# A change to a kernel

A Trainium2 kernel in raw Bass. Each change is traced through the code before it is run; then its result is given, and at the end why.

## The inputs

The reference program's inputs, by name, type and shape:

~~~text
x: float32 [6250, 128]
src: int32 [200000]
dst: int32 [200000]
edge_attr_64: float32 [200000, 64]
edge_type_8: int32 [200000]
edge_weight: float32 [200000]
L0_gnn_W: float32 [128, 128]
L0_gnn_b: float32 [128]
L1_gnn_node_proj_w: float32 [128, 128]
L1_gnn_node_proj_b: float32 [128]
L1_gnn_edge_W: float32 [2, 8, 128, 128]
L1_gnn_edge_b: float32 [2, 8, 128]
L1_gnn_gru_wih: float32 [2, 384, 128]
L1_gnn_gru_whh: float32 [2, 384, 128]
L1_gnn_gru_bih: float32 [2, 384]
L1_gnn_gru_bhh: float32 [2, 384]
L1_gnn_out_w: float32 [128, 128]
L1_gnn_out_b: float32 [128]
L2_gnn_W: float32 [8, 128, 16]
L2_gnn_a: float32 [8, 32, 1]
L2_gnn_ln_gamma: float32 [128]
L2_gnn_ln_beta: float32 [128]
L3_gnn_global_state: float32 [64]
L3_gnn_Wm1: float32 [128, 256]
L3_gnn_bm1: float32 [128]
L3_gnn_Wm2: float32 [128, 128]
L3_gnn_bm2: float32 [128]
L3_gnn_Wu1: float32 [128, 320]
L3_gnn_bu1: float32 [128]
L3_gnn_Wu2: float32 [128, 128]
L3_gnn_bu2: float32 [128]
L3_gnn_ln_g: float32 [128]
L3_gnn_ln_b: float32 [128]
~~~

## The kernel

This version passes the check below. Parts that the changes do not touch are left out, as marked.

~~~python
from contextlib import ExitStack
import concourse.bass as bass
from concourse import mybir
F32 = mybir.dt.float32
BF16 = mybir.dt.bfloat16
I32 = mybir.dt.int32
U8 = mybir.dt.uint8
U32 = mybir.dt.uint32
ALU = mybir.AluOpType
ACT = mybir.ActivationFunctionType
AX = mybir.AxisListType.X
ds = bass.ds
# ... lines 13 to 19 left out
TC = 7
# ... lines 21 to 25 left out
SL = 4
# ... lines 27 to 44 left out
BK = 2 * NT
# ... lines 46 to 56 left out
TB_I = 7
# ... lines 58 to 65 left out
class Chain:
    def __init__(self, eng, sem, per_turn=0, turn=0):
        self.eng, self.sem, self.n, self.base = eng, sem, 0, turn * per_turn
    def step(self, ins):
        ins.then_inc(self.sem, 1)
        self.n += 1
        self.eng.wait_ge(self.sem, self.base + self.n)
def passed(eng, tick):
    eng.sem_inc(tick, 1)
def over(ap, n):
    return ap.unsqueeze(2).to_broadcast([ap.shape[0], ap.shape[1], n])
def rows(ap, n):
    return ap.unsqueeze(1).to_broadcast([ap.shape[0], n, ap.shape[1]])
def build(nc, x, xT, src, dst, edge_type, edge_weight, edge_attr, wpack, mats, rowpack, colpack, out):
    V = nc.vector
# ... lines 81 to 111 left out
    def sems(prefix, names):
        made = [nc.alloc_semaphore(name=f"{prefix}_{n}") for n in names.split()]
        in_stage.extend(made)
        return made
# ... lines 116 to 119 left out
    with ExitStack() as whole:
# ... lines 121 to 152 left out
        S = sb(whole, "S", [P, NT, 2 * H])
# ... lines 154 to 282 left out
        def norm(dve, own, r, st, var_ready, rooted, turn, n, k, out):
# ... lines 284 to 288 left out
            for t in range(TC):
                ins = V.bn_stats(per_tile[:, t, :], r3[:, t, :])
            own.step(ins)
            if not isinstance(turn, int):
                passed(dve, tick)
            for t in range(TC):
                ins = V.bn_aggr(mean_var[:, t, :], per_tile[:, t, :])
            own.step(ins)
# ... lines 297 to 301 left out
            for t in range(TC):
                ins = V.tensor_scalar(o3[:, t, :], r3[:, t, :], mean_var[:, t, 0:1], st[:, 8 * TC + t:8 * TC + t + 1],
                                      ALU.subtract, ALU.mult)
            return ins
# ... lines 306 to 421 left out
                        for c in range(c0, c1):
                            if c >= 2:
                                pe.wait_ge(taken, c - 1)
                            times(pe, hp[:, c % 2], HB[:, c * CW:(c + 1) * CW], w0[:]).then_inc(product, 1)
                    x_times_w(0, 1)
                    pe.wait_ge(mins, 1)
                    pe.transpose(tps[:, 0, :], mm_[:, 0, :], ident[:])
                    pe.transpose(tps[:, 1, :], mm_[:, 1, :], ident[:]).then_inc(turned, 1)
                    pe.wait_ge(nwin, 1)
                    pe.matmul(cps[0:NG, 0:1], upto[0:NG, 0:NG], gm[0:NG, 2:3], start=True, stop=True).then_inc(cums, 1)
                    x_times_w(1, 3)
                    pe.wait_ge(sels, 1)
                    for k in range(KT):
                        mm = pe.matmul(ips[:, k, :], sel[0:NG, k * P:(k + 1) * P], vals[0:NG, :], start=True, stop=True)
                    mm.then_inc(itp, 1)
                    x_times_w(3, 4)
                    pe.wait_ge(lastm, 1)
                    pe.transpose(lps[:], last, ident[:]).then_inc(lastt, 1)
                    pe.wait_ge(tcol, 1)
                    pe.transpose(lps[0:1, 0:NCH], tt[0:NCH, 1:2], ident[0:NCH, 0:NCH])
                    pe.transpose(lps[0:1, NCH:2 * NCH], tt[0:NCH, 2:3], ident[0:NCH, 0:NCH]).then_inc(trow, 1)
                    x_times_w(4, NCH)
                @block.sync
                def _(sp):
                    sp.wait_ge(table, 1)
                    sp.dma_start(items_d.rearrange("(k p) c -> p k c", p=P), itI[:]).then_inc(stored, 16)
                    sp.wait_ge(stored, 16)
        first.close()
        RECS = X[:, 0:5 * NTP * NT // 2].bitcast(BF16).rearrange("p (f b) -> p f b", f=5)
        with ExitStack() as ctx:
            ctx.callback(end_stage)
            itm = sb(ctx, "prep_itm", [P, SL, 4], I32)
            kk = sb(ctx, "prep_kk", [P, 2, GC])
            off = sb(ctx, "prep_off", [P, 2, GC], I32)
            at = sb(ctx, "prep_at", [P, 2, GC, 2], BF16)
            dg = sb(ctx, "prep_dg", [P, GC], I32)
            kg = sb(ctx, "prep_kg", [P, GC])
            wm = sb(ctx, "prep_wm", [P, 2, 4, GC], BF16)
            w2 = sb(ctx, "prep_w2", [P, 2, 3, GC, 2], BF16)
            fld = sb(ctx, "prep_fld", [P, 2, 2, GC])
            key2 = sb(ctx, "prep_key2", [P, GC, 2], BF16)
            win = sb(ctx, "prep_win", [P, GC], I32)
            twin = sb(ctx, "prep_twin", [P, GC, GC])
            lower = sb(ctx, "prep_lower", [P, GC, GC])
            within = sb(ctx, "prep_within", [P, 2, GC])
            rank = sb(ctx, "prep_rank", [P, GC])
            rank2 = sb(ctx, "prep_rank2", [P, GC, 2], BF16)
            pfx = sb(ctx, "prep_pfx", [P, BK], BF16)
            prod = sb(ctx, "prep_prod", [P, GC, BK], BF16)
            RK = sb(ctx, "prep_RK", [P, NG * GC])
            cnt = sb(ctx, "prep_cnt", [P, NT * NT], BF16)
            OJ = sb(ctx, "prep_OJ", [P, 2, GC, BK], BF16)
            OJF = sb(ctx, "prep_OJF", [P, 2, GC, 5, BK], BF16)
            OHr = sb(ctx, "prep_OHr", [P, 2, GC, P], BF16)
            OHd = sb(ctx, "prep_OHd", [P, 2, GC, P], BF16)
            iob = sb(ctx, "prep_iob", [P, P], BF16)
            flag = sb(ctx, "prep_flag", [1, 1])
            tmore = sb(ctx, "prep_tmore", [1, NCH + 1])
            zero = sb(ctx, "prep_zero", [P, P], BF16)
            attrs = wt_early[:, 0:2 * GC // 2 * P].rearrange("p (b q n) -> p b q n", b=2, n=P)
            terms = wt_early[:, 2 * GC // 2 * P:][:, 0:GC * D]
            spare_rows = wt_early[:, 0:NG * GC]
            SIF = OHr[:].rearrange("p a c n -> p (a c n)").bitcast(F32)[:, 0:NG * GC]
            SI = OHd[:].rearrange("p a c n -> p (a c n)").bitcast(I32)[:, 0:NG * GC]
            ET_STEPS = [(0, 2), (2, 4), (4, 6), (6, GC // 2)]
            PS = ps(ctx, "prep_PS", [P, 8, 512])
            tbank = [PS[:, 2, :], PS[:, 7, :]]
            prefix, total = PS[:, 0, 0:BK], PS[:, 1, 0:BK]
            tps = PS[:, 2, 0:NT * 4].rearrange("p (t w) -> p t w", w=4)
            over_all = PS[0:1, 7, 0:1]
            placed = [PS[:, 3 + b, 0:5 * BK] for b in range(2)]
            dps = [PS[0:4, 5 + b, 0:P] for b in range(2)]
            TQ = 4
            NTQ = -(-NT // TQ)
            TB = OJF[:].rearrange("p a c f b -> p (a c f b)")[0:NT, 0:NTP * 2 * P].rearrange("p (i f n) -> p i f n", f=2, n=P)
            item_ready = sems("prep", " ".join(f"item_ready{s}" for s in range(SL)))
            zeroed, posted, hotd, hot_key, scaled, wdone, prefix_ready, prefix_free, hot_rank, place_ready, place_free = sems(
                "prep", "zeroed posted hotd hot_key scaled wdone prefix_ready prefix_free hot_rank place_ready place_free")
            product, done, chain, final, turned, dsq, rooted, tidy, scaled_rows, filled, copied, cleared, over_ready = sems(
                "prep", "product done chain final turned dsq rooted tidy scaled_rows filled copied cleared over_ready")
# ... lines 502 to 507 stand in the diff
            STEPS = KEY_STEPS + RANK_STEPS + ADD_STEPS
            with nc.Block() as block:
                @block.sync
                def _(sp):
                    n = sp.value_load(turns_to[0:1, NCH:NCH + 1], min_val=1, max_val=KCAP // SL)
                    sp.wait_ge(zeroed, 1)
                    def group(s):
                        passed(sp, tick)
                        return sp.value_load(itm[0:1, s % SL, 2:3], min_val=0, max_val=NG - 1)
                    def store_terms(k, s, h):
                        cols = (GC - 6) if h == 0 else 6
                        sp.wait_ge(term_taken, k * 4 + 2 * h + 12)
                        sp.wait_ge(terms_out[h], k * 16 + 48)
                        sp.dma_start(et_d[:, ds(group(s) * GC + h * (GC - 6), cols), :].rearrange("p c f -> p (c f)"),
                                     terms[:, h * (GC - 6) * D:(h * (GC - 6) + cols) * D]).then_inc(terms_out[h], 16)
                    def turn(i, begun):
                        for s in range(SL):
                            k = i * SL + s
                            sp.wait_ge(done, k + 1)
                            sp.dma_start(itm[:, s, :], items_d[ds(k, 1), :].to_broadcast([P, 4])
                                         ).then_inc(item_ready[s], 16)
                            if begun or s >= 2:
                                store_terms(k - 2, s - 2, 1)
                            sp.wait_ge(item_ready[s], i * 16 + 16)
                            sp.dma_start(attrs[:, s % 2].rearrange("p q n -> p (q n)"),
                                         edge_attr[ds(group(s), 1)].rearrange("a p n -> (a p) n")).then_inc(attr_in[s % 2], 16)
                            if begun or s >= 1:
                                store_terms(k - 1, s - 1, 0)
                    turn(0, False)
                    with sp.Fori(1, n) as i:
                        turn(i, True)
                    store_terms(n * SL - 2, SL - 2, 1)
                    store_terms(n * SL - 1, SL - 1, 0)
                    store_terms(n * SL - 1, SL - 1, 1)
                    for h in range(2):
                        sp.wait_ge(terms_out[h], n * (16 * SL) + 48)
                    sp.wait_ge(final, 1)
                    sp.dma_start(tf_d, RECS[:, 0:2, :]).then_inc(ends_out, 16)
                    sp.wait_ge(si_ready, 1)
                    sp.dma_start(si_d, SI).then_inc(slots_out, 16)
                    sp.wait_ge(cleaned, 1)
                    sp.dma_start(rec_d, RECS[:, 0:2, :]).then_inc(slots_out, 16)
                    cut = [0, 5, 10, NTQ]
                    for q0, q1 in zip(cut, cut[1:]):
                        sp.wait_ge(copied, q1)
                        t0, t1 = q0 * TQ, q1 * TQ
                        if q1 == NTQ:
                            sp.wait_ge(cleared, 1)
                            t1 = NTP
                        for f in range(2):
                            sp.dma_start(slot_d[t0:t1, f].rearrange("i j r -> j i r"), TB[:, t0:t1, f, :]).then_inc(slots_out, 16)
                    sp.wait_ge(slots_out, 8 * 16)
                @block.gpsimd
                def _(pool):
# ... lines 562 to 567 stand in the diff
                            pool.wait_ge(item_ready[s], i * 16 + 16)
                            passed(pool, tick)
                            g = pool.value_load(itm[0:1, s, 2:3], min_val=0, max_val=NG - 1)
# ... lines 571 to 576 stand in the diff
                            nc.gpsimd.tensor_copy(dg[:], dstI[:, ds(g * GC, GC)])
                            nc.gpsimd.tensor_copy(kg[:], KEY0[:, ds(g * GC, GC)]).then_inc(taken, 1)
                            pool.wait_ge(taken, k + 1)
                            passed(pool, tick)
                            nc.gpsimd.tensor_scalar(off[:, par], dg[:], itm[:, s, 0:1], None, ALU.subtract)
                            nc.gpsimd.tensor_scalar(kk[:, par], kg[:], itm[:, s, 3:4], None, ALU.subtract)
                            nc.gpsimd.tensor_scalar(at[:, par], over(dg[:], 2), itm[:, s, 0:1], None, ALU.subtract)
                            nc.gpsimd.tensor_copy(fld[:, par], fg[:, 0:2, :])
                            nc.gpsimd.tensor_copy(w2[:, par].rearrange("p f c a -> p (f c) a"),
                                                  over(FLD[:, ds(g, 1), 2:5, :].rearrange("p g f c -> p (g f c)"), 2))
# ... lines 587 to 592 stand in the diff
                @block.scalar
                def _(act):
                    act.wait_ge(zeroed, 1)
                    act.wait_ge(fields_blank, 1)
                    def take_terms(k, h):
                        act.wait_ge(terms_out[h], k * 16 + 48)
                        for st in (2 * h, 2 * h + 1):
                            a, b = ET_STEPS[st]
                            act.wait_ge(term_ready, k * 4 + st + 1)
                            act.copy(terms[:, a * 2 * D:b * 2 * D], tbank[st % 2][:, 0:(b - a) * 2 * D]).then_inc(term_taken, 1)
                    n = act.value_load(turns_to[0:1, NCH:NCH + 1], min_val=1, max_val=KCAP // SL)
                    with act.Fori(0, n) as i:
                        for s in range(SL):
                            k, par = i * SL + s, s % 2
                            act.wait_ge(posted, k + 1)
                            act.wait_ge(hot_key, k + 3)
                            act.wait_ge(place_ready, k + 1)
                            for c in range(GC):
                                for f in range(2):
                                    ins = act.activation(OJF[:, par, c, f, :], OJ[:, par, c, :], ACT.Copy,
                                                         scale=fld[:, par, f, c:c + 1])
                                if c == 4:
                                    take_terms(k, 0)
                            ins.then_inc(scaled, 1)
                            take_terms(k, 1)
                    act.wait_ge(term_taken, n * (4 * SL) + 10)
                    passed(act, tick)
                    act.sem_inc(terms_done, 1)
                    for q in range(NTQ):
                        t0, t1 = q * TQ, min((q + 1) * TQ, NT)
                        act.wait_ge(filled, q + 1)
                        act.copy(TB[:, t0:t1].rearrange("j i f r -> j (i f r)"),
                                 PS[0:NT, 3 + q % 2 * 2:5 + q % 2 * 2].rearrange("p b n -> p (b n)")[:, 0:(t1 - t0) * 2 * P]
                                 ).then_inc(copied, 1)
                        if q == 0:
                            act.wait_ge(dsq, 1)
                            act.activation(dinv[:], dinv[:], ACT.Sqrt).then_inc(rooted, 1)
                @block.vector
                def _(dve):
                    own = Chain(dve, begun)
                    own.step(V.memset(itm[:], 0))
                    own.step(V.memset(acc[0:4, :], 0.0))
                    own.step(V.memset(OJ[:], 0.0))
                    own.step(V.memset(cnt[:], 0.0))
# ... lines 637 to 642 stand in the diff
                    own.step(V.memset(zero[:], 0.0))
                    dve.sem_inc(zeroed, 1)
                    dve.sem_inc(term_taken, 10)
                    for h in range(2):
                        dve.sem_inc(terms_out[h], 48)
                    dve.sem_inc(done, 2)
# ... lines 649 to 654 stand in the diff
                    def pairs(a2, n):
                        return a2.unsqueeze(2).to_broadcast([P, GC, n // 2, 2])
                    def halves(t):
                        return t.rearrange("p c (h a) -> p c h a", a=2)
                    def same_rows(b, n):
                        return b.rearrange("p (h a) -> p h a", a=2).unsqueeze(1).to_broadcast([P, GC, n // 2, 2])
                    def key_hot(k, s, own):
                        par = s % 2
                        n0 = own.n
                        dve.wait_ge(posted, k + 1)
                        dve.wait_ge(hot_key, k + 2)
                        own.step(V.tensor_single_scalar(win[:], off[:, par], 7, op=ALU.arith_shift_right))
                        own.step(V.scalar_tensor_tensor(out=key2[:], in0=over(win[:], 2), scalar=MISS, in1=over(kk[:, par], 2),
# ... lines 668 to 673 stand in the diff
                                                 op=ALU.is_equal))
                        own.step(V.tensor_tensor(out=twin[:], in0=twin[:], in1=lower[:], op=ALU.mult))
                        own.step(V.tensor_reduce(within[:, par], twin[:], AX, ALU.add))
                        own.step(V.scalar_tensor_tensor(out=within[:, par], in0=win[:], scalar=0.0, in1=within[:, par],
                                                        op0=ALU.is_equal, op1=ALU.mult))
                        assert own.n - n0 == KEY_STEPS
                    def places(s):
                        passed(dve, tick)
                        return (dve.value_load(itm[0:1, s, 2:3], min_val=0, max_val=NG - 1),
                                dve.value_load(itm[0:1, s, 3:4], min_val=0, max_val=(NT - 2) * NT),
                                dve.value_load(itm[0:1, s, 1:2], min_val=0, max_val=N - 1))
                    def rank_hot(k, s, own, at_):
                        par = s % 2
                        n0 = own.n
                        g, b0, _ = at_
                        dve.wait_ge(prefix_ready, k + 2)
                        own.step(V.tensor_scalar(cnt[:, ds(b0, BK)], total, 256.0, None, ALU.min))
                        own.step(V.tensor_copy(pfx[:], prefix))
                        dve.sem_inc(prefix_free, 1)
                        dve.wait_ge(hot_key, k + 3)
                        own.step(V.tensor_tensor(out=halves(prod[:]), in0=halves(OJ[:, par]), in1=same_rows(pfx[:], BK),
                                                 op=ALU.mult))
                        own.step(V.tensor_tensor(out=prod[:, :, 0:48], in0=prod[:, :, 0:48], in1=prod[:, :, 50:BK], op=ALU.add))
                        own.step(V.tensor_tensor(out=prod[:, :, 0:24], in0=prod[:, :, 0:24], in1=prod[:, :, 26:50], op=ALU.add))
                        own.step(V.tensor_reduce(rank[:], prod[:, :, 0:26], AX, ALU.add))
                        own.step(V.tensor_tensor(out=rank2[:], in0=over(rank[:], 2), in1=over(within[:, par], 2), op=ALU.add))
                        V.tensor_tensor(out=halves(OHr[:, par]), in0=pairs(rank2[:], P), in1=same_rows(iob[:], P),
                                        op=ALU.is_equal).then_inc(hot_rank, 1)
                        rk = RK[:, ds(g * GC, GC)]
                        own.step(V.tensor_tensor(out=rk, in0=rk, in1=rank2[:, :, 0], op=ALU.max))
                        dve.wait_ge(hot_rank, k + 2)
                        assert own.n - n0 == RANK_STEPS
                    def rec_add(k, s, own, at_):
                        par = s % 2
                        n0 = own.n
                        _, b0, col = at_
                        dve.wait_ge(place_ready, k + 3)
                        rec = RECS[:, :, ds(b0, BK)]
                        own.step(V.tensor_tensor(out=rec, in0=rec, in1=placed[par].rearrange("p (f b) -> p f b", f=5), op=ALU.add))
                        dve.sem_inc(place_free, 1)
                        dve.wait_ge(product, k + 3)
                        own.step(V.tensor_tensor(out=acc[0:4, ds(col, P)], in0=acc[0:4, ds(col, P)], in1=dps[par], op=ALU.add))
                        dve.sem_inc(done, 1)
                        assert own.n - n0 == ADD_STEPS
                    def weigh_keys(k, s):
# ... lines 719 to 728 stand in the diff
                        V.tensor_tensor(out=halves(OHd[:, par]), in0=pairs(at[:, par], P), in1=same_rows(iob[:], P),
                                        op=ALU.is_equal).then_inc(hotd, 1)
                    n = dve.value_load(turns_to[0:1, NCH:NCH + 1], min_val=1, max_val=KCAP // SL)
                    with dve.Fori(0, n) as i:
                        own = Chain(dve, chain)
                        own.base = i * (SL * STEPS)
                        last = places(SL - 2)
                        for s in range(SL):
                            k = i * SL + s
                            now = places((s - 1) % SL)
                            key_hot(k, s, own)
                            rank_hot(k - 1, (s - 1) % SL, own, now)
                            rec_add(k - 2, (s - 2) % SL, own, last)
                            last = now
                            weigh_keys(k, s)
                            window_hot(k, s)
                        assert own.n == SL * STEPS
                        passed(dve, tick)
                    own = Chain(dve, chain)
                    own.base = n * (SL * STEPS)
                    last, now = places(SL - 2), places(SL - 1)
                    rank_hot(n * SL - 1, SL - 1, own, now)
                    rec_add(n * SL - 2, SL - 2, own, last)
                    rec_add(n * SL - 1, SL - 1, own, now)
                    dve.sem_inc(final, 1)
                    own = Chain(dve, tidy)
                    dve.wait_ge(ends_out, 16)
                    high = OJF[:].rearrange("p a c f b -> p (a c f b)")[:, 0:2 * NTP * NT].rearrange("p (f b) -> p f b", f=2)
                    own.step(V.scalar_tensor_tensor(out=RECS[:, 0, :], in0=RECS[:, 0, :], scalar=-1.0, in1=RECS[:, 0, :],
                                                    op0=ALU.mult, op1=ALU.max))
                    own.step(V.tensor_scalar(high, RECS[:, 0:2, :], float(P) + 0.5, float(P), ALU.is_ge, ALU.mult))
                    own.step(V.tensor_tensor(out=RECS[:, 0:2, :], in0=RECS[:, 0:2, :], in1=high, op=ALU.subtract))
                    dve.sem_inc(cleaned, 1)
                    dve.wait_ge(turned, 1)
                    own.step(V.tensor_reduce(deg[:, 0, :], tps[:, :, 0:3], AX, ALU.add))
                    own.step(V.tensor_scalar(deg[:, 0, :], deg[:, 0, :], 1.0, None, ALU.add))
                    own.step(V.tensor_copy(deg[:, 1, :], tps[:, :, 3]))
                    own.step(V.tensor_scalar(dinv[:], deg[:, 0, :], 1e-30, None, ALU.max))
                    own.step(V.reciprocal(dinv[:], dinv[:]))
                    dve.sem_inc(dsq, 1)
                    own.step(V.tensor_reduce(nsum[:], RK[:], AX, ALU.max))
                    own.step(V.tensor_scalar(nsum[:], nsum[:], float(P), None, ALU.is_ge))
                    dve.sem_inc(over_ready, 1)
                    own.step(V.tensor_single_scalar(SI, dstI[:], 7, op=ALU.arith_shift_right))
                    own.step(V.scalar_tensor_tensor(out=SIF, in0=SI, scalar=float(P - 1), in1=RK[:], op0=ALU.mult, op1=ALU.add))
                    own.step(V.scalar_tensor_tensor(out=SIF, in0=SIF, scalar=float(NT), in1=KEY0[:], op0=ALU.mult, op1=ALU.add))
                    own.step(V.tensor_scalar(SI, RK[:], float(P), 1e7, ALU.is_ge, ALU.mult))
                    own.step(V.tensor_tensor(out=SIF, in0=SIF, in1=SI, op=ALU.max))
                    dve.wait_ge(spares, 1)
                    own.step(V.tensor_tensor(out=SI, in0=SIF, in1=spare_rows, op=ALU.min))
                    dve.sem_inc(si_ready, 1)
                    dve.wait_ge(rooted, 1)
                    own.step(V.scalar_tensor_tensor(out=dinv[:], in0=deg[:, 0, :], scalar=0.0, in1=dinv[:],
                                                    op0=ALU.is_gt, op1=ALU.mult))
                    for c in range(NCH):
                        hb = tiles3(HB[:, c * CW:(c + 1) * CW])
                        V.tensor_tensor(out=hb, in0=hb, in1=over(dinv[:, c * TC:(c + 1) * TC], D),
                                        op=ALU.mult).then_inc(scaled_rows, 1)
                    own.step(V.tensor_scalar(KEY0[:], dstI[:], float(FAR), None, ALU.subtract))
                    own.step(V.scalar_tensor_tensor(out=KEY0[:], in0=RK[:], scalar=float(P), in1=KEY0[:],
                                                    op0=ALU.is_ge, op1=ALU.mult))
                    own.step(V.tensor_scalar(d2I, KEY0[:], float(FAR), None, ALU.add))
                    dve.wait_ge(copied, NTQ)
                    V.memset(TB[:, NT:NTP], 0.0).then_inc(cleared, 1)
                    own.step(V.tensor_scalar(cntinv[:], deg[:, 1, :], 1.0, None, ALU.max))
                    own.step(V.reciprocal(cntinv[:], cntinv[:]))
                    own.step(V.tensor_scalar(has[:], deg[:, 1, :], 0.0, None, ALU.is_gt))
                    dve.wait_ge(totalled, 1)
                    own.step(V.tensor_scalar(flag[:], over_all, 0.0, None, ALU.is_gt))
                    own.step(V.tensor_scalar(tmore[:], turns_to[:, 0:NCH + 1], float(SL // FS), None, ALU.mult))
                    own.step(V.tensor_scalar(tmore[:], tmore[:], flag[:, 0:1], None, ALU.mult))
                    own.step(V.tensor_scalar(tmore[:, NCH:], tmore[:, NCH:], 1.0, None, ALU.max))
                    own.step(V.tensor_copy(turns_o[:], tmore[:]))
                @block.tensor
                def _(pe):
                    def ranks(i, s):
                        k, par = i * SL + s, s % 2
                        pe.wait_ge(item_ready[s], i * 16 + 16)
                        passed(pe, tick)
                        b0 = pe.value_load(itm[0:1, s, 3:4], min_val=0, max_val=(NT - 2) * NT)
                        pe.wait_ge(hot_key, k + 3)
                        pe.wait_ge(prefix_free, k + 1)
                        held = cnt[:, ds(b0, BK)]
                        pe.matmul(prefix, identb[:], held, start=True, stop=False)
                        for c in range(GC):
                            pe.matmul(prefix, trib[:], OJ[:, par, c, :], start=False, stop=c == GC - 1)
                        pe.matmul(total, identb[:], held, start=True, stop=False)
                        for c in range(GC):
                            mm = pe.matmul(total, onesb[:], OJ[:, par, c, :], start=False, stop=c == GC - 1)
                        mm.then_inc(prefix_ready, 1)
                    def place(k, s):
                        par = s % 2
# ... lines 821 to 826 stand in the diff
                                           start=c == 0, stop=c == GC - 1)
                        mm.then_inc(place_ready, 1)
                    def degrees(k, s):
                        par = s % 2
                        pe.wait_ge(hotd, k + 3)
                        pe.wait_ge(done, k + 3)
                        for c in range(GC):
                            mm = pe.matmul(dps[par], wm[:, par, :, c], OHd[:, par, c, :], start=c == 0, stop=c == GC - 1)
                        mm.then_inc(product, 1)
                    def edge_terms(i, s, h):
                        k = i * SL + s
                        if h == 0:
                            pe.wait_ge(attr_in[s % 2], i * (16 * SL // 2) + s // 2 * 16 + 16)
                        for st in (2 * h, 2 * h + 1):
                            pe.wait_ge(term_taken, k * 4 + st + 9)
                            a, b = ET_STEPS[st]
                            for q in range(a, b):
                                mm = pe.matmul(tbank[st % 2][:, (q - a) * 2 * D:(q - a + 1) * 2 * D], attrs[:, s % 2, q, :],
                                               W(W_M1E, 2), start=True, stop=True)
                            mm.then_inc(term_ready, 1)
                    pe.wait_ge(zeroed, 1)
                    pe.wait_ge(fields_blank, 1)
                    pe.matmul(prefix, zero[:], zero[:, 0:BK], start=True, stop=True)
                    pe.matmul(total, zero[:], zero[:, 0:BK], start=True, stop=True).then_inc(prefix_ready, 1)
                    pe.matmul(placed[0], zero[:], OJF[:, 0, 0].rearrange("p f b -> p (f b)"), start=True, stop=True
                              ).then_inc(place_ready, 1)
                    for b in range(2):
                        pe.matmul(dps[b], zero[:, 0:4], zero[:], start=True, stop=True).then_inc(product, 1)
                    n = pe.value_load(turns_to[0:1, NCH:NCH + 1], min_val=1, max_val=KCAP // SL)
                    with pe.Fori(0, n) as i:
                        for s in range(SL):
                            k = i * SL + s
                            edge_terms(i, s, 0)
                            ranks(i, s)
                            place(k - 1, (s - 1) % SL)
                            edge_terms(i, s, 1)
                            degrees(k, s)
                    place(n * SL - 1, SL - 1)
                    pe.wait_ge(final, 1)
                    pe.wait_ge(terms_done, 1)
                    for t in range(NT):
                        mm = pe.transpose(tps[:, t, :], acc[0:4, t * P:(t + 1) * P], ident[0:4, 0:4])
                    mm.then_inc(turned, 1)
                    pe.wait_ge(cleaned, 1)
                    for q in range(NTQ):
                        if q >= 2:
                            pe.wait_ge(copied, q - 1)
                        for i in range(q * TQ, min((q + 1) * TQ, NT)):
                            b, a = 3 + q % 2 * 2 + (i - q * TQ) // 2, (i - q * TQ) % 2 * 2 * P
                            for f in range(2):
                                mm = pe.matmul(PS[0:NT, b, a + f * P:a + f * P + P], RECS[:, f, i * NT:(i + 1) * NT], identb[:],
                                               start=True, stop=True)
                        mm.then_inc(filled, 1)
                    pe.wait_ge(over_ready, 1)
                    pe.matmul(over_all, nsum[:], ones[:, 0:1], start=True, stop=True).then_inc(totalled, 1)
        parts.close()
        with ExitStack() as ctx:
            ctx.callback(end_stage)
            TF = sb(ctx, "ty_TF", [P, 2, NTP * NT], BF16)
            work = sb(ctx, "ty_work", [P, 6 * NP * TBC], BF16)
            POH = work[:, 0:2 * NP * TBC].rearrange("p (b a n) -> p b a n", b=2, a=NP)
            FP = work[:, 2 * NP * TBC:].rearrange("p (b n a f) -> p b n a f", b=2, a=NP, f=2)
            TB = work[0:QC, 0:NT * P].rearrange("q (i n) -> q i n", n=P)
            rt = acc[:, 14 * TBC:(14 + NP) * TBC].rearrange("p (a n) -> p a n", a=NP)
            rk = acc[:, 10 * TBC:11 * TBC]
            rk2 = sb(ctx, "ty_rk2", [P, TBC, 2], BF16)
            RH = sb(ctx, "ty_RH", [P, 2, TBC, CAP], BF16)
            iob = sb(ctx, "ty_iob", [P, P], BF16)
            srcT = sb(ctx, "ty_srcT", [P, NT, NP, QP], BF16)
            recV = sb(ctx, "ty_recV", [P, NT, NP, QP], BF16)
            C = acc[:, 0:NT * NT]
            cj = acc[:, 7 * TBC:8 * TBC]
            c1, c2 = (acc[:, (k + 8) * TBC:(k + 9) * TBC] for k in range(2))
            m = sb(ctx, "ty_m", [P, OVK, NT])
            mI = sb(ctx, "ty_mI", [P, OVK, NT], I32)
            fI = sb(ctx, "ty_fI", [P, OVK, NT], I32)
            ovf = sb(ctx, "ty_ovf", [P, OVK, NT, 4], BF16)
            cnt = sb(ctx, "ty_cnt", [P, 2, NT])
            cntb = sb(ctx, "ty_cntb", [P, NT], BF16)
            sl2 = sb(ctx, "ty_sl2", [P, OVK, NT, 2], BF16)
# ... lines 907 to 919 left out
            with nc.Block() as block:
# ... lines 921 to 936 left out
                def _(act):
                    for b in range(NT // TB_I):
                        act.wait_ge(placed, b + 1)
                        for h, (lo, hi) in enumerate(((0, HALF), (HALF, TB_I))):
                            at = PS[:, 4 + 2 * (b % 2) + h, 0:(hi - lo) * QP * 8].rearrange("p (i q a f) -> p i a q f", q=QP, a=NP, f=2)
                            for i in range(hi - lo):
                                act.activation(srcT[:, b * TB_I + lo + i], at[:, i, :, :, 0], ACT.Abs)
                                ins = act.copy(recV[:, b * TB_I + lo + i], at[:, i, :, :, 1])
                        ins.then_inc(taken, 1)
# ... lines 946 to 950 left out
                def _(dve):
# ... lines 952 to 958 left out
                    def fields(b):
# ... lines 960 to 971 left out
                        own.step(V.tensor_tensor(out=FP[:, par, :, :, 1], in0=over(TF[:, 1, at], NP), in1=oh.rearrange("p a n -> p n a"),
                                                 op=ALU.mult))
                    def ranks(b):
# ... lines 975 to 978 left out
                        own.step(V.tensor_copy(rk2[:], over(rk, 2)))
# ... lines 980 to 999 left out
                    for k in range(OVK):
                        own.step(V.tensor_reduce(m[:, k], Cv, AX, ALU.max))
                        own.step(V.tensor_tensor(out=acc[:, NT * NT:2 * NT * NT].rearrange("p (i j) -> p i j", j=NT), in0=Cv,
                                                 in1=over(m[:, k], NT), op=ALU.not_equal))
# ... lines 1004 to 1025 left out
                    for k in range(OVK):
                        own.step(V.tensor_scalar(sl2[:, k], over(cnt[:, 1], 2), float(k), None, ALU.add))
# ... lines 1028 to 1106 left out
        def aggregate(name, table, index, stage, rest=None, attr=False, sl=SL, typed=None, over_only=False):
            to = turns_t if typed is not None else turns_o if rest or over_only else turns_to[:, (sl // SL - 1) * (NCH + 1):(sl // SL) * (NCH + 1)]
            weighted, factored = rest == "weights", rest == "factors"
            with ExitStack() as ctx:
# ... lines 1111 to 1153 left out
                with nc.Block() as block:
# ... lines 1155 to 1228 left out
                    def _(dve):
# ... lines 1230 to 1245 left out
                        def items(i):
# ... lines 1247 to 1251 left out
                            def one_hot(s):
# ... lines 1253 to 1255 left out
                                for a in range(2):
                                    oh = V.scalar_tensor_tensor(
                                        out=OH[:, s % 2, :, a * HP:(a + 1) * HP], in0=over(dst_of[:, ds(g[s] * GC, GC)], HP),
                                        scalar=itm[:, s, 0:1], in1=rows(count[:, a, :], GC), op0=ALU.subtract, op1=ALU.is_equal)
                                if weighted:
                                    own.step(oh)
                                    oh = V.tensor_tensor(out=OH[:, s % 2], in0=OH[:, s % 2],
                                                         in1=over(wgt[:, ds(g[s] * GC, GC)], P), op=ALU.mult)
                                oh.then_inc(oh_ready, 1)
                            def own_part(s, h=0):
                                if factored:
                                    dve.wait_ge(gathered[s][0], i * 16 * GC + 16 * GC)
                                    dve.wait_ge(ex_in[s], i * 32 + 32)
                                    V.tensor_tensor(out=G[:, s].rearrange("p c (h j) -> p (c h) j", h=H),
                                                    in0=G[:, s].rearrange("p c (h j) -> p (c h) j", h=H),
                                                    in1=over(exs[:, s], HD),
# ... lines 1272 to 1283 left out
                            for s in range(sl):
                                k = i * sl + s
                                if typed is not None:
                                    for t in range(T):
# ... lines 1288 to 1290 left out
                                        V.scalar_tensor_tensor(out=OT[:, t % 2], in0=over(typ[:, ds(g[s] * GC, GC)], P), scalar=float(t),
# ... lines 1292 to 1382 left out
        def block_pass(name, recd=None):
            gcn, edge_own = name == "gcn", name == "mpnn"
            with ExitStack() as ctx:
# ... lines 1386 to 1416 left out
                with nc.Block() as block:
# ... lines 1418 to 1476 left out
                    def _(dve):
# ... lines 1478 to 1483 left out
                        if not gcn and not edge_own:
# ... lines 1485 to 1487 left out
                            for c in range(NCH):
                                hb = HB[:, c * CW:(c + 1) * CW].rearrange("p (q j) -> p q j", j=HD)
                                V.tensor_tensor(out=hb, in0=hb, in1=over(denf[:, c * TC * H:(c + 1) * TC * H], HD),
# ... lines 1491 to 1507 left out
                        def target_hot(n, v):
# ... lines 1509 to 1511 left out
                            V.tensor_tensor(out=hd[:, par, 0:nb], in0=over(recd[:, ds(n * (2 * NT) + (ip * NT + at), nb)], P),
                                            in1=rows(iota1[:], nb), op=ALU.is_equal).then_inc(hotD, 1)
                        def weigh(n, v):
# ... lines 1515 to 1527 left out
                            elif gcn:
                                if nb > 12:
                                    V.tensor_scalar(msg[:, par, 12], odd, recw[:, ds(n * (2 * NT) + (ip * NT + at + 12), 1)], None, ALU.mult)
                                V.tensor_tensor(out=msg[:, par, 0:12], in0=gp[par],
                                                in1=over(recw[:, ds(n * (2 * NT) + (ip * NT + at), 12)], P),
                                                op=ALU.mult).then_inc(weighed, 1)
                            else:
                                if nb > 12:
                                    V.tensor_tensor(out=msg[:, par, 12].rearrange("p (h j) -> p h j", h=H),
                                                    in0=odd.rearrange("p (h j) -> p h j", h=H), in1=over(exr[:, ip, at + 12], HD), op=ALU.mult)
                                V.tensor_tensor(out=msg[:, par, 0:12].rearrange("p b (h j) -> p (b h) j", h=H),
                                                in0=gp[par].rearrange("p b (h j) -> p (b h) j", h=H),
                                                in1=over(exr[:, ip, at:at + 12].rearrange("p b h -> p (b h)"), HD),
# ... lines 1541 to 1628 left out
        def typed_pass(name, l):
            with ExitStack() as ctx:
# ... lines 1631 to 1662 left out
                with nc.Block() as block:
# ... lines 1664 to 1718 left out
                    def _(dve):
# ... lines 1720 to 1732 left out
                        own.step(V.tensor_copy(recv2[:], over(recv, 2)))
# ... lines 1734 to 1924 left out
        def gcn_end(ctx, name, PS, buf, st, acc_ready, done):
# ... lines 1926 to 1932 left out
            class GcnEnd(Stage):
# ... lines 1934 to 1994 left out
                def vector(self, dve, c):
# ... lines 1996 to 1999 left out
                    own.step(V.tensor_tensor(out=r3, in0=r3, in1=over(dinv[:, c * TC:(c + 1) * TC], D), op=ALU.mult))
# ... lines 2001 to 2198 left out
        def mpnn_end(ctx, name, PS, buf, st, acc_ready, done):
# ... lines 2200 to 2204 left out
            class MpnnEnd(Stage):
# ... lines 2206 to 2224 left out
                def vector(self, dve, c):
# ... lines 2226 to 2229 left out
                    own.step(V.tensor_tensor(out=u3, in0=tiles3(mp), in1=over(cntinv[:, att], D), op=ALU.mult))
                    own.step(V.tensor_tensor(out=u, in0=u, in1=xp, op=ALU.add))
                    own.step(V.tensor_tensor(out=r3, in0=over(has[:, att], D), in1=rows(bias[:, B_V, :], TC), op=ALU.mult))
# ... lines 2233 to 2268 left out
        with ExitStack() as ctx:
# ... lines 2270 to 2280 left out
            with nc.Block() as block:
# ... lines 2282 to 2286 left out
                def _(dve):
# ... lines 2288 to 2293 left out
                    own.step(V.tensor_tensor(out=sjm[:, :, 0:H], in0=S[:, :, H:2 * H], in1=over(real[:], H), op=ALU.mult))
                    own.step(V.tensor_scalar(sjm[:, :, H:2 * H], sjm[:, :, 0:H], -1.0, None, ALU.mult))
                    own.step(V.tensor_tensor(out=sjm[:], in0=sjm[:], in1=over(below[:], 2 * H), op=ALU.add))
# ... lines 2297 to 2299 left out
                    own.step(V.tensor_copy(recS2[:], over(recS, 2)))
# ... lines 2301 to 2556 left out
        def attention(name):
            sl = FS
            with ExitStack() as ctx:
# ... lines 2560 to 2582 left out
                with nc.Block() as block:
# ... lines 2584 to 2656 left out
                    def _(dve):
# ... lines 2658 to 2664 left out
                        with dve.Fori(0, n) as i:
# ... lines 2666 to 2673 left out
                            for s in range(sl):
# ... lines 2675 to 2686 left out
                                V.tensor_tensor(out=ohl[s % 2], in0=over(srcl[:], P), in1=rows(iota_row[:], GC), op=ALU.is_equal)
# ... lines 2688 to 2693 left out
                                for q in range(NQ):
                                    dve.wait_ge(exh_free, (k + 1) * NQ + q + 1)
                                    for c in range(2):
                                        j = 2 * q + c
                                        last = V.scalar_tensor_tensor(
                                            out=exh[:, (s * NQ + q) % NX, c], in0=over(iota_row[:, 0:NT], H),
# ... lines 2700 to 2708 left out
                        if name == "at":
                            V.scalar_tensor_tensor(out=low, in0=den[:], scalar=DEN_LOW, in1=over(real[:], H), op0=ALU.is_lt,
# ... lines 2711 to 2843 left out
~~~

## The check

Each version is built for the chip and then run in the instruction-level simulator with its race detector on. The run must end, and the outputs must be finite and agree with the reference within bounds. A version can fail by a data race, a semaphore race, a deadlock, NaN or inf, wrong values, a read of memory that it has not written, or a refusal by the build. The simulator fills memory that was never written with NaN and refuses most reads of bytes that still belong to an earlier tile.

## Change 1, to the kernel above

~~~diff
--- before.py
+++ after.py
@@ -502,6 +502,7 @@
             totalled, slots_out, begun, taken = sems("prep", "totalled slots_out begun taken")
             fields_blank, ends_out, cleaned = sems("prep", "fields_blank ends_out cleaned")
             attr_in = sems("prep", "attr_in0 attr_in1")
+            wrest, = sems("prep", "wrest")
             terms_out = sems("prep", "terms_out0 terms_out1")
             term_ready, term_taken, terms_done, spares, si_ready = sems("prep", "term_ready term_taken terms_done spares si_ready")
             KEY_STEPS, RANK_STEPS, ADD_STEPS = 6, 8, 2
@@ -562,6 +563,13 @@
                     nc.gpsimd.memset(OJF[:], 0.0).then_inc(fields_blank, 1)
                     pool.wait_ge(zeroed, 1)
                     n = pool.value_load(turns_to[0:1, NCH:NCH + 1], min_val=1, max_val=KCAP // SL)
+                    def weigh_rest(k, s):
+                        par = s % 2
+                        pool.wait_ge(hot_key, k + 3)
+                        for a in range(1, 3):
+                            ins = nc.gpsimd.tensor_tensor(out=OJF[:, par, :, 2 + a, :], in0=OJ[:, par], in1=over(w2[:, par, a, :, 0], BK),
+                                                          op=ALU.mult)
+                        ins.then_inc(wrest, 1)
                     with pool.Fori(0, n) as i:
                         for s in range(SL):
                             k, par = i * SL + s, s % 2
@@ -571,6 +579,7 @@
                             pool.wait_ge(hot_key, k + 1)
                             pool.wait_ge(scaled, k + 1)
                             pool.wait_ge(wdone, k + 1)
+                            pool.wait_ge(wrest, k + 1)
                             pool.wait_ge(product, k + 1)
                             pool.wait_ge(hotd, k + 1)
                             fg = FLD[:, ds(g, 1)].rearrange("p g f c -> p (g f) c")
@@ -587,6 +596,9 @@
                             nc.gpsimd.tensor_copy(wm[:, par, 0:3], fg[:, 2:5, :]).then_inc(posted, 1)
                             pool.wait_ge(posted, k + 1)
                             passed(pool, tick)
+                            weigh_rest(k - 1, s - 1)
+                    pool.wait_ge(place_ready, n * SL)
+                    weigh_rest(n * SL - 1, SL - 1)
                     pool.wait_ge(terms_done, 1)
                     pool.iota(spare_rows, [[P, NG * GC]], base=NSLOT, channel_multiplier=1,
                               allow_small_or_imprecise_dtypes=True).then_inc(spares, 1)
@@ -637,6 +649,7 @@
                     own.step(V.memset(RK[:], 0.0))
                     own.step(V.memset(within[:], 0.0))
                     own.step(V.memset(wm[:], 1.0))
+                    own.step(V.memset(w2[:], 0.0))
                     own.step(V.tensor_copy(iob[:], iota_row[:]))
                     own.step(V.tensor_tensor(out=lower[:], in0=over(iota_row[:, 0:GC], GC), in1=rows(iota_row[:, 0:GC], GC),
                                              op=ALU.is_gt))
@@ -649,6 +662,7 @@
                     dve.sem_inc(hot_key, 2)
                     dve.sem_inc(scaled, 2)
                     dve.sem_inc(wdone, 2)
+                    dve.sem_inc(wrest, 1)
                     dve.sem_inc(hotd, 2)
                     dve.sem_inc(place_free, 1)
                     dve.wait_ge(fields_blank, 1)
@@ -668,6 +682,7 @@
                                                         op0=ALU.mult, op1=ALU.add))
                         dve.wait_ge(scaled, k + 1)
                         dve.wait_ge(wdone, k + 1)
+                        dve.wait_ge(wrest, k + 1)
                         V.tensor_tensor(out=halves(OJ[:, par]), in0=pairs(key2[:], BK), in1=same_rows(iob[:, 0:BK], BK),
                                         op=ALU.is_equal).then_inc(hot_key, 1)
                         own.step(V.tensor_tensor(out=twin[:], in0=over(key2[:, :, 0], GC), in1=rows(key2[:, :, 0], GC),
@@ -719,10 +734,8 @@
                         par = s % 2
                         dve.wait_ge(hot_key, k + 3)
                         dve.wait_ge(place_ready, k + 1)
-                        for a in range(3):
-                            ins = V.tensor_tensor(out=halves(OJF[:, par, :, 2 + a, :]), in0=halves(OJ[:, par]),
-                                                  in1=pairs(w2[:, par, a], BK), op=ALU.mult)
-                        ins.then_inc(wdone, 1)
+                        V.tensor_tensor(out=halves(OJF[:, par, :, 2, :]), in0=halves(OJ[:, par]),
+                                        in1=pairs(w2[:, par, 0], BK), op=ALU.mult).then_inc(wdone, 1)
                     def window_hot(k, s):
                         par = s % 2
                         dve.wait_ge(product, k + 1)
@@ -821,6 +834,7 @@
                         pe.wait_ge(hot_rank, k + 2)
                         pe.wait_ge(scaled, k + 3)
                         pe.wait_ge(wdone, k + 3)
+                        pe.wait_ge(wrest, k + 3)
                         pe.wait_ge(place_free, k + 2)
                         for c in range(GC):
                             mm = pe.matmul(placed[par], OHr[:, par, c, :], OJF[:, par, c].rearrange("p f b -> p (f b)"),
~~~

### Trace

1. The diff in order.
   - Semaphore `wrest` is added through `sems("prep", "wrest")`.
   - `weigh_rest(k, s)` is added on Pool. It waits on `hot_key`, multiplies `OJ[:, par]` by `w2[:, par, a, :, 0]` for a = 1, 2 into `OJF[:, par, :, 3]` and `[..., 4, :]`, and increments `wrest`.
   - The Pool loop head gains `pool.wait_ge(wrest, k + 1)`.
   - The Pool loop tail gains `weigh_rest(k - 1, s - 1)`. After the loop come `pool.wait_ge(place_ready, n * SL)` and `weigh_rest(n * SL - 1, SL - 1)`.
   - DVE zeroes `w2` in its prologue.
   - DVE adds 1 to `wrest`.
   - `key_hot` gains `dve.wait_ge(wrest, k + 1)`.
   - `weigh_keys` keeps only field 2 (a = 0), with `wdone` on that instruction.
   - PE's `place` gains `pe.wait_ge(wrest, k + 3)`.

2. Operands of the new Pool instruction. `w2` is `[P, 2, 3, GC, 2]`, so `w2[:, par, a, :, 0]` is `[P, GC]` and `over(.., BK)` is `[P, GC, BK]`. `OJ[:, par]` is `[P, GC, BK]`, and so is `OJF[:, par, :, 2 + a, :]`. All are bf16 in SBUF, and none is in PSUM, which GpSimd cannot reach. The multiply accumulates nothing. Both copies in the last axis of `w2` hold the same value, because `over(..., 2)` fills them, so index 0 equals what `pairs` read. Fields 2 (DVE), 3 and 4 (Pool), and 0 and 1 (`act.activation` with `f in range(2)`) together make five, each written by one engine.

3. Count of `wrest`. DVE gives 1. Pool's iteration k calls `weigh_rest(k - 1)`, so `wrest` is k + 2 after iteration k, that is j + 3 after `weigh_rest(j)`. `place(j)` waits for j + 3, which is exact. `key_hot(k)` and Pool's head wait for k + 1, which is `weigh_rest(k - 2)`, the last reader of the same parity. With SL = 4 and n turns, the last call is j = 4n - 1 and brings `wrest` to 4n + 2; the last `place(4n - 1)` waits for 4n + 2. The counts agree.

4. Could different increments meet one `wrest` wait? Pool's head at k = 0 waits for 1, and Pool's own increment follows that wait, so only DVE's increment can meet it. Afterwards Pool alone increments, in queue order. `place(-1)` waits for 2, which takes both. No ambiguity remains.

5. First trip, k = 0: `weigh_rest(-1, -1)` has par = -1 % 2 = 1 and waits `hot_key >= 2`, given by `dve.sem_inc(hot_key, 2)`. It reads `OJ[:, 1]`, zeroed by `V.memset(OJ[:], 0.0)`, and `w2[:, 1]`. Is that half of `w2` written? Pool's k = 0 copy fills only `w2[:, 0]`. The new `own.step(V.memset(w2[:], 0.0))` fills both, before `zeroed`, which Pool awaits. The product is zero, not NaN, and `place(-1)` adds zero.

6. The `w2` memset lengthens the prologue chain on `begun` by one. `Chain.step` counts for itself, the printed prep code has no other wait on `begun`, and `KEY_STEPS`, `RANK_STEPS` and `ADD_STEPS` count other steps. The wait and multiply in `weigh_keys` were never `own.step`, so the assertions keep their totals.

7. Is `OJF` still being read by PE when Pool writes it? `weigh_rest(k - 1)` in iteration k overwrites what `place(k - 3)` reads, and the loop has no wait on `place_ready`. The iteration does wait `product >= k + 1`. PE's prologue gives 2 and `degrees(j)` brings `product` to j + 3, so k + 1 means `degrees(k - 2)` has finished. In PE's iteration k - 2, `place(k - 3)` is issued before `degrees(k - 2)`. The Trainium skill (TensorE: Matmul & The Clock Gate) says that MATMULs complete in program order, so that completion covers the earlier read. For k = 5: `product >= 6` is `degrees(3)`, issued after `place(2)`, and `weigh_rest(4)` shares parity 0 with item 2. At k = 1, `product >= 2` is the second `dps` matmul, after the prologue's read of `OJF[:, 0, 0]`.

8. After the loop no new `product` wait exists. `weigh_rest(4n - 1)` needs `place(4n - 3)`. `place_ready` starts at 1 and reaches j + 3 after `place(j)`, so 4n is `place(4n - 3)`. The line `pool.wait_ge(place_ready, n * SL)` is exact.

9. `OJ` and `w2` reuse. `OJ` for item k - 1 is ready at `hot_key >= k + 2`, the value after `key_hot(k - 1)`. Its next writer, `key_hot(k + 1)`, waits `wrest >= k + 2`, which is `weigh_rest(k - 1)`. Pool rewrites `w2` of that parity in iteration k + 1 after the same value. DVE's remaining read of a = 0 is covered by the retained `wdone >= k + 1`. Pool's read of `w2` follows `pool.wait_ge(posted, ...)` for its item, one iteration earlier. The cores also stay on their own partitions: there is no cross-partition access here.

10. `OJF` was blanked by Pool's memset; is `weigh_rest(-1)` ordered after it? PE waits `fields_blank` before its first `dps` matmul, and Pool waits `product >= 1` at k = 0. That chains the memset's completion to the write.

11. Deadlock, middle trip k: DVE's `key_hot(k)` needs `weigh_rest(k - 2)` in Pool's iteration k - 1. That call needs `hot_key` k + 1 (`key_hot(k - 2)`) and that iteration's heads, all of item k - 3. `rec_add(k - 2)` needs `place(k - 2)`, in PE's iteration k - 1, which needs the same `weigh_rest(k - 2)`. `place(k - 1)` needs `weigh_rest(k - 1)`, in Pool's iteration k. That iteration's item load needs `done >= k + 1`, which is `rec_add(k - 4)`; its heads need `degrees(k - 2)` and `weigh_keys(k - 2)`. All precede `key_hot(k)` or `place(k - 1)`. Posting of item k comes before the new call, so `key_hot(k)` is not blocked by it.

12. Does the last trip close? `place(4n - 1)` waits on the post-loop call, which needs `key_hot(4n - 1)` (`hot_key` 4n + 2) and `place(4n - 3)`, both inside the loops. Then `final` follows from `rec_add(4n - 1)`. Pool's later `terms_done` wait depends on Act, which needs no Pool work after the loop. The waits form no cycle.

13. Late reuse of `OJF` as `high` and `TB`: DVE writes `high` after its own `rec_add(4n - 1)`, which waits `place_ready` 4n + 2. That `place` waited for the last `wrest`. Pool's final write is therefore ordered before the reuse.

14. Space grows by nothing in SBUF or PSUM. One semaphore is added; the total is in left-out lines, against the 256 on the core, of which some are reserved.

15. Forecast: no fault found. The riskiest access is Pool's in-loop write of `OJF` fields 3 and 4 without a `place_ready` wait. It is closed by `pool.wait_ge(product, k + 1)` together with PE's in-order completion, and after the loop by the explicit `place_ready` wait. The remaining doubt is how the detector credits that order and the unseen semaphore total.

Verdict before the run: it passes the check (chance of passing: 88 in 100).

### Result

The version passed the check. It also gave the right result on a Trainium2 chip.

## Why change 1 passed

A near version failed with a data race:

~~~text
RaceCondition: Single-core race (core 0)
WRITE(prep_OJF) without proper synchronization with prior op READ(prep_OJF) which is PE instruction #7293, but this WRITE is only synchronized with PE instructions through #7258.
Prior Instruction I-2766 :  PE Matmult wait:S[prep_place_free]>=R[PE_tmp_2505] out=[dt.float32@prep_PS_set+2048:[[4096, 128], [1, 490]]] in=[dt.bfloat16@prep_OJF_set+6860:[[13720, 128], [1, 490]], dt.bfloat16@prep_OHr_set+1792:[[3584, 128], [1, 128]]] start_tensor_calc=True stop_tensor_calc=False tile_size=(128, 128) tile_position=(0, 0) 
[cut]
~~~

From that version to this one:

~~~diff
--- before.py
+++ after.py
@@ -598,4 +598,5 @@
                             passed(pool, tick)
                             weigh_rest(k - 1, s - 1)
+                    pool.wait_ge(place_ready, n * SL)
                     weigh_rest(n * SL - 1, SL - 1)
                     pool.wait_ge(terms_done, 1)
~~~

The riskiest place is Pool's last `weigh_rest(n * SL - 1, SL - 1)`, which overwrites parity 1 of `OJF` (fields 3 and 4), last read by `place(4n - 3)`.

Inside the loop, `pool.wait_ge(product, k + 1)` protects it. It means `degrees(k - 2)` is done, and PE issued `place(k - 3)`, the last reader of the buffer written, before that. A skill page states that MATMULs complete in program order.

After the loop that cover is one item short. The last `product` wait, 4n, is `degrees(4n - 3)`, which PE issues one iteration before `place(4n - 3)`. `pool.wait_ge(place_ready, n * SL)` closes this: one prologue increment plus one per `place` from item -1 makes 4n the completion of `place(4n - 3)`.

The near version lacks only that line. Its message names as prior read a matmul waiting on `prep_place_free`, with input at `prep_OJF_set+6860`, half of the row of 13720 and so parity 1, and output at +2048, which is 4 × 512: `placed[1]`. The write was synchronized through PE #7258 and the read was #7293. The writing instruction is cut off, but the single differing line makes the final `weigh_rest` the likely one.

The rule, from the message and the code: a write must be ordered after the last read of its buffer. The chip result was also right.

The trace in hindsight. The forecast was right. Steps 7 and 8 decided it: step 7 covers the in-loop write through `product`, and step 8 sees that after the loop "no new `product` wait exists" and that 4n on `place_ready` is `place(4n - 3)`. The near version's race confirms that this line is needed.

The recounts agree: `wrest` reaches 4n + 2, `place(j)` brings `place_ready` to j + 3, and `hot_key` ends at 4n + 2.

The pass settles the doubt in step 14, where the semaphore total lay in left-out lines. It also shows that the checker accepts the in-loop order that step 7 drew from PE's in-order completion.

To carry over. When work on a double-buffered tile moves to another engine one item late, recount the call after the loop separately: a wait at each trip's head that covers the in-loop writes may leave the drained last item one reader short.
